# A change to a kernel

A Trainium2 kernel in raw Bass. Each change is traced through the code before it is run; then its result is given, and at the end why.

## The inputs

From the reference program:

~~~python
kernel_name = 'mk_xattn_seq_d1_seqx_r4_0bd340'
~~~

The reference program's inputs, by name, type and shape:

~~~text
x: float32 [8, 112, 256]
ctx_1024: float32 [8, 375, 256]
L0_xattn_W_qkv: float32 [768, 256]
L0_xattn_b_qkv: float32 [768]
L0_xattn_W_o: float32 [256, 256]
L0_xattn_b_o: float32 [256]
L0_xattn_ln_gamma: float32 [256]
L0_xattn_ln_beta: float32 [256]
~~~

## The kernel

This version passes the check below. Parts that the changes do not touch are left out, as marked.

~~~python
from contextlib import ExitStack
import numpy as np
import concourse.bass as bass
from concourse import mybir
F32 = mybir.dt.float32
F32R = mybir.dt.float32r
ACT = mybir.ActivationFunctionType
ALU = mybir.AluOpType
AX_X = mybir.AxisListType.X
B, Q, KV, D, H, DK = 8, 112, 375, 256, 16, 16
EPS = 1e-5
PART = 128
EC = D // PART
NC = 3
KC = KV // NC
KVP = KV + 1
NP = H // 2
NG = H // 4
UNITS = NG * NC
GB = 3
VW = DK + 1
SIDES = 2 * DK
KROW = NP * KVP
Q_STACKS = ((0, 1), (1, 3), (3, 6), (6, B))
NQ = len(Q_STACKS)
# ... lines 26 to 71 stand in the diff
    _i, _u = divmod(_n, UNITS)
    MAX_HEADS.append(range(_h, min(B * H, _h + (FIRST_HEADS[_i] if _i < len(FIRST_HEADS) else HEADS)[_u])))
assert MAX_HEADS[-1].stop == B * H
def build(nc, x_nat, xT, ctxT, wT, woT, b_cols, bv_cols, b_o, gamma, beta, out):
    ctx = ExitStack()
    with ctx:
        def sb(name, shape, dt=F32):
            return ctx.enter_context(nc.sbuf_tensor(name, shape, dt))
        def sem(name):
            return ctx.enter_context(nc.semaphore(name))
# ... lines 82 to 95 left out
        q_hl = sb("q_hl", [PART, 2, 2, GB, Q], F32R)
        q_stack = [sb(f"q_stack{k}", [PART, 2, NP, b1 - b0, Q], F32R) for k, (b0, b1) in enumerate(Q_STACKS)]
        x_hl = (q_stack[3][:, :, :, :, :].rearrange("p s a b q -> p (s a b q)")[:, 0:2 * EC * B * Q]
                .rearrange("p (s e n) -> p s e n", s=2, e=EC))
        v_sb = [sb(f"v_sb{i}", [PART, NC, H, VW]) for i in range(VR)]
        ident = sb("ident", [PART, PART])
        bqk = sb("bqk", [PART, 4])
        bv = sb("bv", [PART, EC])
        bo_rows = sb("bo_rows", [Q, D])
# ... lines 105 to 116 stand in the diff
        z = [sb(f"z{i}", [Q, D]) for i in range(2)]
        stats = sb("stats", [Q, 6])
        mv = [sb(f"mv{i}", [Q, 2]) for i in range(2)]
        var_eps = sb("var_eps", [Q, 1])
        minus_half = sb("minus_half", [Q, 1])
        rstd = sb("rstd", [Q, 1])
        yo = [sb(f"yo{i}", [Q, D]) for i in range(2)]
# ... lines 124 to 129 left out
        bqk_in, bv_in, const_in, xb_in = sem("bqk_in"), sem("bv_in"), sem("const_in"), sem("xb_in")
        w_in = [sem(f"w_in{k}") for k in range(3)]
        x_in = [sem(f"x_in{g}") for g in range(NQ)]
        c_in = [sem(f"c_in{i}") for i in range(2)]
        q_in = [[sem(f"q_in{k}_{side}") for side in range(2)] for k in range(NQ)]
        k_in = [[sem(f"k_in{i}_{t}") for t in range(2)] for i in range(3)]
        shift_in = [sem(f"shift_in{i}") for i in range(2)]
        half_in = [sem(f"half_in{t}") for t in range(2)]
        stored = [sem(f"stored{i}") for i in range(2)]
        w_hi, w_lo, wv_lo, x_hi, x_lo = sem("w_hi"), sem("w_lo"), sem("wv_lo"), sem("x_hi"), sem("x_lo")
        c_hi, c_lo, c_pad = sem("c_hi"), sem("c_lo"), sem("c_pad")
        ident_clear, ident_ready = sem("ident_clear"), sem("ident_ready")
        pv_clear = sem("pv_clear")
        k_ones = [sem(f"k_ones{i}") for i in range(3)]
        q_clear = [sem(f"q_clear{k}") for k in range(NQ)]
        v_ones, bv_ready = sem("v_ones"), sem("bv_ready")
        m_full = [sem(f"m_full{i}") for i in range(len(JOBS))]
        q_hi, q_lo, k_hi, k_lo = sem("q_hi"), sem("q_lo"), sem("k_hi"), sem("k_lo")
# ... lines 148 to 154 stand in the diff
        bias_ready, xb_ready = sem("bias_ready"), sem("xb_ready")
        z_ready, stats_ready, mv_ready = sem("z_ready"), sem("stats_ready"), sem("mv_ready")
        half_ready, var_ready = sem("half_ready"), sem("var_ready")
        half_taken, half_norm, half_normT = sem("half_taken"), sem("half_norm"), sem("half_normT")
        last_scaled, last_ready = sem("last_scaled"), sem("last_ready")
        rstd_ready, y_ready, y_scaled, yo_ready = sem("rstd_ready"), sem("y_ready"), sem("y_scaled"), sem("yo_ready")
        W_ORDER = (1, 0, 2)
        WIDE = UNITS * (B - 2) + HALF
# ... lines 163 to 168 left out
        def q_stack_of(b):
            return [b0 <= b < b1 for b0, b1 in Q_STACKS].index(True)
        def m_job(*job):
            m = [job in jobs for jobs in JOBS].index(True)
            return m, JOBS[m].index(job)
# ... lines 174 to 180 stand in the diff
            "OT": lambda b: (o_norm_ready, b + 1),
            "ONT": lambda b: (o_normT_ready, b + 1),
            "OUT": lambda b: (z_ready, b + 1),
            "OT_HALF": lambda k: (half_norm, k + 1),
            "ONT_HALF": lambda k: (half_normT, k + 1),
        }
        def wait_full(eng, *job):
            m, n = m_job(*job)
            eng.wait_ge(m_full[m], n + 1)
            return m_bank[m]
# ... lines 191 to 198 left out
        def stack_q(queue, k, side):
            n = Q_STACKS[k][1] - Q_STACKS[k][0]
            queue.wait_ge(q_hi, 2 * k + 2)
            queue.wait_ge(q_lo, 2 * k + 2)
            queue.wait_ge(q_clear[k], 1)
            for slot, part in enumerate((0, 0, 1)):
                first = SPREAD * DK * side + slot
                to = q_stack[k][first:first + SPREAD * (DK - 1) + 1:SPREAD, side, :, :, :]
                at = 64 * side
                queue.dma_start(
                    to.rearrange("d a b q -> d a (b q)").bitcast(F32),
                    q_parts(k)[at:at + 64, part, :, 0:n, :].rearrange("r t b q -> r t (b q)").bitcast(F32)
                ).then_inc(q_in[k][side], 16)
        block = ctx.enter_context(nc.Block())
        @block.sync
        def _(sp):
# ... lines 215 to 217 left out
            def load_x(k):
                sp.dma_start(x_raw[:, :, q_rows(k)], xsrc[:, :, q_rows(k)]).then_inc(x_in[k], 16)
            def load_context(b):
                if b >= 2:
                    sp.wait_ge(c_lo, b - 1)
                sp.dma_start(c_raw[b % 2][:, :, 0:KV], csrc[:, :, b, :]).then_inc(c_in[b % 2], 16)
            def load_w(k):
                sp.dma_start(w_raw[:, :, k * D:(k + 1) * D], wsrc[:, :, k * D:(k + 1) * D]).then_inc(w_in[k], 16)
# ... lines 226 to 229 left out
            load_context(1)
            load_x(1)
            load_x(2)
            load_x(3)
            load_context(2)
            def stack_k(b, t):
# ... lines 236 to 242 stand in the diff
                    last = SPREAD * (SIDES - 1) + slot
                    sp.dma_start(
                        k_stack[b % 3][slot:last + 1:SPREAD, HP * t:HP * (t + 1), :].rearrange("r a n -> r (a n)")
                        .bitcast(F32),
                        k_hl[b % 2][:, part, t, :].bitcast(F32)).then_inc(k_in[b % 3][t], 16)
            def store(b):
                if b < B - 1:
                    sp.wait_ge(yo_ready, b + 1)
                else:
                    sp.wait_ge(last_ready, 1)
                sp.dma_start(out[b], yo[b % 2][:, :]).then_inc(stored[b % 2], 16)
            stack_k(0, 0)
            stack_q(sp, 0, 0)
            stack_k(0, 1)
            load_context(3)
            for t in range(2):
# ... lines 259 to 280 stand in the diff
        @block.gpsimd
        def _(pool):
            nc.gpsimd.memset(q_stack[0][:].bitcast(F32), 0.0).then_inc(q_clear[0], 1)
            nc.gpsimd.memset(k_stack[0][:].bitcast(F32), 1.0).then_inc(k_ones[0], 1)
            nc.gpsimd.memset(k_stack[1][:].bitcast(F32), 1.0).then_inc(k_ones[1], 1)
            at = slice(2 * D, 3 * D)
            pool.wait_ge(w_hi, W_ORDER.index(2) + 1)
            nc.gpsimd.tensor_tensor(w_hl[1][:, :, at], w_raw[:, :, at], w_hl[0][:, :, at].bitcast(F32),
                                    op=ALU.subtract).then_inc(wv_lo, 1)
# ... lines 290 to 295 left out
            nc.gpsimd.memset(q_stack[1][:].bitcast(F32), 0.0).then_inc(q_clear[1], 1)
            def context_lo(b):
                pool.wait_ge(c_hi, b + 1)
                nc.gpsimd.tensor_tensor(c_hl[b % 2][:, 1, :, :], c_raw[b % 2][:, :, :],
                                        c_hl[b % 2][:, 0, :, :].bitcast(F32), op=ALU.subtract).then_inc(c_lo, 1)
            pool.wait_ge(c_lo, 2)
            context_lo(2)
            nc.gpsimd.memset(k_stack[2][:].bitcast(F32), 1.0).then_inc(k_ones[2], 1)
            pool.wait_ge(x_lo, 2)
            for k in range(2, NQ):
                pool.wait_ge(x_hi, k + 1)
# ... lines 307 to 313 stand in the diff
            for tile, source in ((bo_rows, b_o), (g_rows, gamma), (be_rows, beta)):
                pool.dma_start(tile[:], source.partition_broadcast(Q)).then_inc(const_in, 16)
            pool.wait_ge(x_lo, NQ)
            pool.dma_start(xb[:, :, :], x_nat.rearrange("b q d -> q b d")).then_inc(xb_in, 16)
            def clear_q():
                for t in range(2):
                    wait_full(pool, "Q", 3, t)
                for side in range(2):
                    for a in range(NP):
                        last = nc.gpsimd.memset(q_stack[3][:, side, a, :, :].bitcast(F32), 0.0)
                last.then_inc(q_clear[3], 1)
            def subtract_k(b, t):
# ... lines 326 to 335 stand in the diff
            def inverse_deviation(b):
                pool.wait_ge(mv_ready, b + 1)
                if b < B - 1:
# ... lines 339 to 343 left out
            def scale_rows(b):
# ... lines 345 to 347 left out
                nc.gpsimd.tensor_scalar(yo[b % 2][:, :], z[b % 2][:, :], mv[b % 2][:, 0:1], rstd[:, 0:1],
                                        op0=ALU.subtract, op1=ALU.mult).then_inc(y_ready, 1)
                pool.wait_ge(y_ready, b + 1)
                nc.gpsimd.tensor_tensor(yo[b % 2][:, :], yo[b % 2][:, :], g_rows[:, :],
                                        op=ALU.mult).then_inc(y_scaled, 1)
# ... lines 353 to 372 stand in the diff
        @block.scalar
        def _(act):
            wsrc = wT.rearrange("(e p) n -> p e n", p=PART)
            def load_w(k):
                act.dma_start(w_raw[:, :, k * D:(k + 1) * D], wsrc[:, :, k * D:(k + 1) * D]).then_inc(w_in[k], 16)
# ... lines 378 to 382 left out
            def w_hi_part(k):
                act.wait_ge(w_in[k], 16)
                nc.scalar.copy(w_hl[0][:, :, k * D:(k + 1) * D], w_raw[:, :, k * D:(k + 1) * D]).then_inc(w_hi, 1)
            def context_hi(b):
                act.wait_ge(c_in[b % 2], 16 * (b // 2 + 1))
# ... lines 388 to 394 stand in the diff
                if k >= 2:
                    for side in range(2):
                        act.wait_ge(q_in[k - 1][side], 48)
                n = Q_STACKS[k][1] - Q_STACKS[k][0]
                nc.scalar.activation(q_parts(k)[:, 0, t, 0:n, :],
                                     src[:, 0:q_width(k)].rearrange("p (b q) -> p b q", b=n),
                                     ACT.Identity,
                                     bias=bqk[:, t:t + 1]).then_inc(q_hi, 1)
            def k_hi_part(b, t):
                src = wait_full(act, "K", b, t)
                if b >= 2:
                    act.wait_ge(k_in[(b - 2) % 3][t], 48 * ((b - 2) // 3 + 1))
                nc.scalar.activation(k_hl[b % 2][:, 0, t, :], src[:, 0:KVP], ACT.Identity,
                                     bias=bqk[:, 2 + t:3 + t]).then_inc(k_hi, 1)
            def take_k(b, t):
                src = wait_full(act, "K", b, t)
                if b > AHEAD:
                    act.wait_ge(k_lo, 2 * (b - 1) + t + 1)
                nc.scalar.activation(k_full[:, t, :], src[:, 0:KVP], ACT.Identity,
                                     bias=bqk[:, 2 + t:3 + t]).then_inc(k_taken, 1)
                act.wait_ge(k_taken, 2 * (b - AHEAD) + t + 1)
                act.wait_ge(k_in[(b - 2) % 3][t], 48 * ((b - 2) // 3 + 1))
                nc.scalar.copy(k_hl[b % 2][:, 0, t, :], k_full[:, t, :]).then_inc(k_hi, 1)
            def v_part(b, n):
                src = wait_full(act, "V", b, n)
                if b >= VR:
                    act.wait_ge(pv_done, NG * (b - VR + 1))
                else:
                    act.wait_ge(v_ones, b + 1)
                c0, chunks = (0, 2) if n == 0 else (2, 1)
                nc.scalar.copy(v_sb[b % VR][0:KC, c0:c0 + chunks, :, 0:DK],
                               src[0:KC, 0:chunks * D].rearrange("p (c h d) -> p c h d", c=chunks, h=H)
                               ).then_inc(v_ready, 1)
# ... lines 428 to 438 left out
            for n in range(2):
                v_part(0, n)
            x_hi_part(1)
            for t in range(2):
                k_hi_part(1, t)
            context_hi(2)
            for t in range(2):
                q_hi_part(1, t)
            v_part(1, 0)
            for k in range(2, NQ):
# ... lines 449 to 468 stand in the diff
                act.wait_ge(pv_done, NG * (b + 1))
                if b >= 2:
                    m, n = m_job("OT", b - 2)
                    act.wait_ge(m_full[m], n + 1)
                nc.scalar.copy(o_raw[b % 2][:, :], pv_bank[:, 0:NG * Q]).then_inc(o_raw_ready, 1)
            def take_half(k):
                b = B - 1
                act.wait_ge(pv_done, NG * b + NG // 2 * (k + 1))
                if k == 0:
                    wait_full(act, "OT", b - 2)
                at = slice(NG // 2 * Q * k, NG // 2 * Q * (k + 1))
                nc.scalar.copy(o_raw[b % 2][:, at], pv_of(b, NG // 2 * k)[:, at]).then_inc(half_taken, 1)
            def take_half_t(k):
                src = wait_full(act, "ONT_HALF", k)
                nc.scalar.copy(o_normT[(B - 1) % 2][:, k, :], src[:, 0:Q]).then_inc(half_normT, 1)
            def take_o_norm_t(b, *job):
                src = wait_full(act, *job)
                if job[0] == "MT":
                    act.wait_ge(shift_ready, job[1] + 2)
                nc.scalar.copy(o_normT[b % 2][:, :, :],
                               src[:, 0:EC * Q].rearrange("p (k q) -> p k q", k=EC)).then_inc(o_normT_ready, 1)
            for i in range(B):
                for u in range(UNITS):
                    n = UNITS * i + u
                    act.wait_ge(st_full, n + 1)
                    if n >= PR:
                        act.wait_ge(pv_done, (n - PR) // NC + 1)
                    nc.scalar.activation(
                        p_tile[0:KC, n % PR, :, :],
                        st_of(n)[0:KC, 0:4 * Q].rearrange("p (j q) -> p j q", j=4),
# ... lines 499 to 529 stand in the diff
            take_half_t(1)
        @block.vector
        def _(dve):
# ... lines 533 to 536 left out
            def x_lo_part(k):
                dve.wait_ge(x_hi, k + 1)
                at = q_rows(k)
                nc.vector.tensor_tensor(x_hl[:, 1, :, at], x_raw[:, :, at], x_hl[:, 0, :, at].bitcast(F32),
                                        op=ALU.subtract).then_inc(x_lo, 1)
            def w_lo_part(k):
                dve.wait_ge(w_hi, W_ORDER.index(k) + 1)
                at = slice(k * D, (k + 1) * D)
                nc.vector.tensor_tensor(w_hl[1][:, :, at], w_raw[:, :, at], w_hl[0][:, :, at].bitcast(F32),
                                        op=ALU.subtract).then_inc(w_lo, 1)
            def context_lo(b):
                dve.wait_ge(c_hi, b + 1)
                nc.vector.tensor_tensor(c_hl[b % 2][:, 1, :, :], c_raw[b % 2][:, :, :],
                                        c_hl[b % 2][:, 0, :, :].bitcast(F32), op=ALU.subtract).then_inc(c_lo, 1)
            def q_lo_part(k, t):
                m, _ = m_job("Q", k, t)
                dve.wait_ge(q_hi, 2 * k + t + 1)
                n = Q_STACKS[k][1] - Q_STACKS[k][0]
                nc.vector.scalar_tensor_tensor(
                    out=q_parts(k)[:, 1, t, 0:n, :],
                    in0=m_bank[m][:, 0:q_width(k)].rearrange("p (b q) -> p b q", b=n),
                    scalar=bqk[:, t:t + 1], in1=q_parts(k)[:, 0, t, 0:n, :].bitcast(F32),
                    op0=ALU.add, op1=ALU.subtract).then_inc(q_lo, 1)
            def k_lo_part(b, t):
                m, _ = m_job("K", b, t)
                dve.wait_ge(k_hi, 2 * b + t + 1)
                nc.vector.scalar_tensor_tensor(
                    out=k_hl[b % 2][:, 1, t, :], in0=m_bank[m][:, 0:KVP], scalar=bqk[:, 2 + t:3 + t],
                    in1=k_hl[b % 2][:, 0, t, :].bitcast(F32), op0=ALU.add, op1=ALU.subtract).then_inc(k_lo, 1)
            def bias_rows():
                src = wait_full(dve, "BIAS")
                dve.wait_ge(const_in, 48)
                nc.vector.tensor_tensor(bo_rows[:, :], src[0:Q, 0:D], bo_rows[:, :], op=ALU.add).then_inc(bias_ready, 1)
# ... lines 570 to 576 left out
            for t in range(2):
                q_lo_part(0, t)
            context_lo(1)
# ... lines 580 to 582 left out
            for t in range(2):
                k_lo_part(1, t)
            def head_max(n):
                b, h = n // H, n % H
# ... lines 587 to 614 stand in the diff
                dve.wait_ge(rden_ready, b + 1)
                nc.vector.tensor_tensor(o_norm[b % 2][:, :, :], src[:, :, 0:DK],
                                        rden[:, :, :].to_broadcast([Q, H, DK]), op=ALU.mult
                                        ).then_inc(o_norm_ready, 1)
            def layer_norm(b):
                src = wait_full(dve, "OUT", b)
                dve.wait_ge(xb_ready, b + 1)
                if b >= 2:
                    dve.wait_ge(y_ready, b - 1)
                nc.vector.tensor_tensor(z[b % 2][:, :], src[0:Q, D:2 * D], xb[:, b, :], op=ALU.add).then_inc(z_ready, 1)
                dve.wait_ge(z_ready, b + 1)
                nc.vector.bn_stats(stats[:, :], z[b % 2][:, :]).then_inc(stats_ready, 1)
                dve.wait_ge(stats_ready, b + 1)
                nc.vector.bn_aggr(mv[b % 2][:, :], stats[:, :]).then_inc(mv_ready, 1)
# ... lines 629 to 631 left out
                    last = nc.vector.tensor_copy(bv_rows[:, e, :], bv[:, e:e + 1].to_broadcast([PART, Q]))
                last.then_inc(bv_ready, 1)
            for n in range(EARLY_HEADS):
# ... lines 635 to 685 stand in the diff
                nc.vector.reciprocal(rden[:, at, :], src[:, :, DK:VW]).then_inc(rden_ready, 1)
                dve.wait_ge(rden_ready, B + k)
                nc.vector.tensor_tensor(o_norm[(B - 1) % 2][:, at, :], src[:, :, 0:DK],
                                        rden[:, at, :].to_broadcast([Q, H // 2, DK]), op=ALU.mult
                                        ).then_inc(half_norm, 1)
            normalise_half(0)
            layer_norm(B - 2)
            normalise_half(1)
            b = B - 1
            last = wait_full(dve, "OUT", b)[0:Q, D:2 * D]
# ... lines 696 to 704 left out
            nc.vector.scalar_tensor_tensor(out=yo[b % 2][:, :], in0=last, scalar=mv[b % 2][:, 0:1],
                                           in1=g_rows[:, :], op0=ALU.subtract, op1=ALU.mult).then_inc(last_scaled, 1)
# ... lines 707 to 711 left out
        def _(pe):
# ... lines 713 to 729 left out
            def q_project(k, t):
                dst, full = claim("Q", k, t)
                project(dst[:, 0:q_width(k)], lambda a, e: w_hl[a][:, e, t * PART:(t + 1) * PART],
                        lambda a, e: x_hl[:, a, e, q_rows(k)],
                        ((x_hi, k + 1), (w_hi, w_split(0))), (x_lo, k + 1), (w_lo, w_split(0))).then_inc(full, 1)
            def k_project(b, t):
                dst, full = claim("K", b, t)
# ... lines 737 to 749 left out
            def scores_for_max(n):
                b, h = n // H, n % H
                if h % (H // 2) == 0:
                    pe.wait_ge(k_in[b % 3][h // (H // 2)], 48 * (b // 3 + 1))
                k = q_stack_of(b)
                if h < 2 and b == Q_STACKS[k][0]:
                    pe.wait_ge(q_in[k][h], 48)
                if n >= MR:
                    pe.wait_ge(max_read, n - MR + 1)
                side = h % 2
                nc.tensor.matmul(mx_bank[n % MR][0:Q, 0:KVP],
                                 q_stack[k][:, side, q_pair(h // 2), b - Q_STACKS[k][0], :],
# ... lines 762 to 776 stand in the diff
                qk = q_stack_of(i)
# ... lines 778 to 784 stand in the diff
                elif n < WIDE + len(wide_ring):
                    pe.wait_ge(max_read, B * H)
                else:
                    pe.wait_ge(exp_done, n - len(wide_ring) + 1)
                for k in range(2):
                    last = nc.tensor.matmul(st_of(n)[0:KC, k * 2 * Q:(k + 1) * 2 * Q],
                                            k_stack[i % 3][:, 2 * g + k, c * KC:(c + 1) * KC],
                                            q_stack[qk][:, :, q_pair(2 * g + k), i - Q_STACKS[qk][0], :], start=True, stop=True)
                last.then_inc(st_full, 1)
            def values(b, g, chunks=range(NC)):
                pe.wait_ge(exp_done, UNITS * b + NC * g + chunks[-1] + 1)
                if g == 0 and chunks[0] == 0:
                    pe.wait_ge(v_ready, 2 * b + 2)
# ... lines 798 to 809 left out
            def transpose_o(b):
                dst, full = claim("OT", b)
                pe.wait_ge(o_raw_ready, b + 1)
                for g in range(NG):
                    last = nc.tensor.transpose(dst[0:Q, g * PART:(g + 1) * PART],
                                               o_raw[b % 2][:, g * Q:(g + 1) * Q], ident[:, :])
                last.then_inc(full, 1)
# ... lines 817 to 823 left out
            def transpose_o_norm(b):
                dst, full = claim("ONT", b)
                norm_columns(dst, b).then_inc(full, 1)
            def out_project(b):
                dst, full = claim("OUT", b)
                pe.wait_ge(o_normT_ready, b + 1)
                for k in range(EC):
                    last = nc.tensor.matmul(dst[0:Q, D:2 * D], o_normT[b % 2][:, k, :], wo[:, k, :],
                                            start=(k == 0), stop=(k == EC - 1))
                last.then_inc(full, 1)
            def transpose_half(k):
                dst, full = claim("OT_HALF", k)
# ... lines 836 to 841 left out
            def residual():
                dst, _ = claim("OUT", B - 1)
                pe.wait_ge(max_read, B * H)
                pe.wait_ge(xb_ready, B)
                nc.tensor.matmul(dst[0:Q, D:2 * D], ident[0:Q, 0:Q], xb[:, B - 1, :], start=True, stop=False)
            def transpose_norm_half(k):
                dst, full = claim("ONT_HALF", k)
                pe.wait_ge(half_norm, k + 1)
                flat = o_norm[(B - 1) % 2][:, :, :].rearrange("q h d -> q (h d)")
                nc.tensor.transpose(dst[:, 0:Q], flat[:, k * PART:(k + 1) * PART], ident[0:Q, 0:Q]).then_inc(full, 1)
# ... lines 852 to 858 left out
            def bias_of_values():
                pe.wait_ge(bv_ready, 1)
                dst, full = claim("BIAS")
# ... lines 862 to 885 left out
            pe.wait_ge(v_ready, 4)
            pe.wait_ge(pv_clear, 1)
            for i in range(B):
                for u in range(UNITS):
# ... lines 890 to 898 left out
                            values(*divmod(group, NG))
                    if i == 0:
                        for kind, *at in FIRST_JOBS.get(u, ()):
# ... lines 902 to 923 stand in the diff
                        transpose_o_norm(B - 2)
                    if u == UNITS - 1 and i == B - 1:
                        transpose_half(0)
# ... lines 927 to 936 stand in the diff
            transpose_norm_half(0)
            values(B - 1, NG - 1, range(NC - 1))
            values(B - 1, NG - 1, range(NC - 1, NC))
# ... lines 940 to 972 left out
~~~

## The check

Each version is built for the chip and then run in the instruction-level simulator with its race detector on. The run must end, and the outputs must be finite and agree with the reference within bounds. A version can fail by a data race, a semaphore race, a deadlock, NaN or inf, wrong values, a read of memory that it has not written, or a refusal by the build. The simulator fills memory that was never written with NaN and refuses most reads of bytes that still belong to an earlier tile. The race detector takes semaphore waits and drains, with what follows from them, as order. Queue order serves between TensorE's matmuls and transposes, except in the row-tile case below; on another engine it does not order a compute instruction's write after an earlier compute instruction's read, whatever the distance. It also counts as data races, when nothing orders them, two engines on one PSUM bank and 32-partition quadrant, reads included; two matmuls from different row tiles of one tiling mode into one bank and quadrant; and two Pool instructions in which different Q7 cores both read or both write the same 16 partitions, the cores being counted from each operand's start partition. A wait on an engine's compute instruction covers its earlier compute instructions. Most reads of SBUF or PSUM bytes last written under another tensor's name are refused, padding included.

## Change 1, to the kernel above

~~~diff
--- before.py
+++ after.py
@@ -26,46 +26,45 @@
 HP = NP // 2
 SPREAD = PART // SIDES
 PRODUCTS = ((0, 0), (0, 1), (1, 0))
-AHEAD = 3
+AHEAD = 2
 VR = AHEAD + 1
 PR = 3 * NC
 MR = 3
-U_OUT, U_OT, U_BIAS, U_Q = 2, 6, 1, 2
-U_K = (3, 5)
-U_V = ((11, 11, 11), (11, 11, 11), (10, 11, 9))
+U_OUT, U_OT, U_BIAS, U_Q = 2, 6, 1, 1
+U_K = ((4, 6), (3, 5))
+U_V = ((9, 10, 11), (10, 11, 9))
 HALF = UNITS // 2
-NORM_WITH = {3: 0, 4: 1, 5: 2, 6: 4, 7: 5}
-U_MT = (11, 11, 8, 8, 8, 8, 7)
-U_NEGATE = (10, 10, 7, 7, 7, 7, 6)
+NORM_WITH = {3: 0, 4: 1, 5: 2, 6: 3, 7: 5}
+U_MT = (10, 8, 8, 8, 8, 8, 8)
 EARLY_HEADS = 14
-EARLY_JOBS = {1: ("Q", 1, 0), 3: ("Q", 1, 1), 5: ("V", 1, 0), 7: ("V", 1, 1), 9: ("MT", 0, 0), 10: ("V", 1, 2),
-              11: ("K", 2, 0), 13: ("K", 2, 1)}
-FIRST_JOBS = {1: (("MT", 0, 1), ("V", 2, 0)), 2: (("V", 2, 1),), 3: (("V", 2, 2),), 4: (("Q", 2, 0),), 5: (("Q", 2, 1),)}
-FIRST_K = (6, 8)
+EARLY_JOBS = {1: ("Q", 1, 0), 3: ("Q", 1, 1), 5: ("V", 1, 0), 7: ("V", 1, 1), 9: ("MT", 0, 0), 10: ("V", 1, 2)}
+FIRST_JOBS = {1: (("MT", 0, 1),), 7: (("Q", 2, 0),), 8: (("Q", 2, 1),)}
 S0_JOBS = [("Q", 0, 0), ("K", 1, 0), ("V", 1, 0), ("MT", 0, 0)]
 S1_JOBS = [("Q", 0, 1), ("K", 1, 1), ("V", 1, 1)]
-M0_JOBS = [("K", 0, 0), ("V", 0, 0), ("Q", 1, 0), ("K", 2, 0), ("V", 2, 0), ("Q", 2, 0)]
-M1_JOBS = [("K", 0, 1), ("V", 0, 1), ("Q", 1, 1), ("K", 2, 1), ("MT", 0, 1), ("V", 2, 1), ("Q", 2, 1)]
+M0_JOBS = [("K", 0, 0), ("V", 0, 0), ("Q", 1, 0)]
+M1_JOBS = [("K", 0, 1), ("V", 0, 1), ("Q", 1, 1), ("MT", 0, 1)]
 for _i in range(B - AHEAD):
     if _i == 1:
         M1_JOBS.append(("BIAS",))
-    if _i in (1, 2):
-        M1_JOBS.append(("Q", 3, _i - 1))
+    if _i in (2, 3):
+        M0_JOBS.append(("Q", 3, _i - 2))
     if _i >= 3:
         M1_JOBS.append(("OUT", _i - 3))
     M0_JOBS.append(("K", _i + AHEAD, 0))
     M1_JOBS.append(("K", _i + AHEAD, 1))
+    if _i == 0:
+        M0_JOBS.append(("Q", 2, 0))
+        M1_JOBS.append(("Q", 2, 1))
     if _i >= 1:
         M1_JOBS.append(("OT", _i - 1))
-    (M1_JOBS if _i < 2 else M0_JOBS).append(("MT", _i + 1))
+    (M1_JOBS if _i == 0 else M0_JOBS).append(("MT", _i + 1))
     M0_JOBS.append(("V", _i + AHEAD, 0))
     M1_JOBS.append(("V", _i + AHEAD, 1))
-M0_JOBS += [("OT", 4), ("MT", 6), ("OT", 5), ("OT", 6), ("OT_HALF", 0), ("ONT_HALF", 0)]
-M1_JOBS += [("OUT", 2), ("ONT", 3), ("OUT", 3), ("OUT", 4), ("MT", 7), ("OUT", 5), ("ONT", 6), ("OUT", 6), ("OT_HALF", 1),
-            ("ONT_HALF", 1)]
+M0_JOBS += [("OT", 5), ("MT", 7), ("OT", 6), ("OT_HALF", 0), ("ONT_HALF", 0)]
+M1_JOBS += [("OUT", 3), ("ONT", 4), ("OUT", 4), ("OUT", 5), ("ONT", 6), ("OUT", 6), ("OT_HALF", 1), ("ONT_HALF", 1)]
 JOBS = (M0_JOBS, M1_JOBS, S0_JOBS, S1_JOBS, [("OUT", B - 1)])
-HEADS = (2, 1, 1, 2, 1, 2, 1, 1, 2, 1, 2, 1)
-FIRST_HEADS = ((2, 1, 2, 2, 2, 2, 2, 2, 2, 1, 1, 1), (1, 1, 2, 1, 2, 1, 2, 2, 2, 1, 2, 1), (2, 1, 2, 1, 2, 2, 2, 1, 1, 1, 2, 1))
+HEADS = (2, 2, 2, 1, 2, 1, 2, 1, 1, 1, 1, 0)
+FIRST_HEADS = ((2, 1, 2, 2, 2, 2, 2, 2, 2, 2, 2, 1),)
 MAX_HEADS = []
 for _n in range(B * UNITS):
     _h = MAX_HEADS[-1].stop if MAX_HEADS else EARLY_HEADS
@@ -105,12 +104,10 @@
         g_rows = sb("g_rows", [Q, D])
         be_rows = sb("be_rows", [Q, D])
         mx = [sb(f"mx{i}", [Q, 2, NP]) for i in range(2)]
-        neg_m = [sb(f"neg_m{i}", [Q, 2, 2, NP], F32R) for i in range(2)]
-        shift = [sb(f"shift{i}", [2 * 2 * NP, Q], F32R) for i in range(2)]
+        shift = [sb(f"shift{i}", [2 * NP, 2, Q], F32R) for i in range(2)]
         o_raw = [sb(f"o_raw{i}", [PART, NG * Q]) for i in range(2)]
         bv_rows = o_raw[1][:, 0:EC * Q].rearrange("p (e q) -> p e q", e=EC)
-        neg_half = [sb(f"neg_half{t}", [Q, 2, 2, HP], F32R) for t in range(2)]
-        shift_half = [sb(f"shift_half{t}", [2 * NP, Q], F32R) for t in range(2)]
+        shift_half = [sb(f"shift_half{t}", [NP, 2, Q], F32R) for t in range(2)]
         rden = sb("rden", [Q, H, 1])
         o_norm = [sb(f"o_norm{i}", [Q, H, DK]) for i in range(2)]
         o_normT = [sb(f"o_normT{i}", [PART, EC, Q]) for i in range(2)]
@@ -148,7 +145,7 @@
         k_taken = sem("k_taken")
         v_ready = sem("v_ready")
         max_full, max_read = sem("max_full"), sem("max_read")
-        neg_hi, neg_ready, shift_ready = sem("neg_hi"), sem("neg_ready"), sem("shift_ready")
+        shift_hi, shift_ready = sem("shift_hi"), sem("shift_ready")
         st_full, exp_done, pv_done = sem("st_full"), sem("exp_done"), sem("pv_done")
         o_raw_ready, rden_ready = sem("o_raw_ready"), sem("rden_ready")
         o_norm_ready, o_normT_ready = sem("o_norm_ready"), sem("o_normT_ready")
@@ -174,7 +171,7 @@
         last_read = {
             "Q": lambda k, t: (q_lo, 2 * k + t + 1),
             "K": lambda b, t: (k_lo, 2 * b + t + 1) if b < AHEAD else (k_taken, 2 * (b - AHEAD) + t + 1),
-            "V": lambda b, n: (v_ready, 2 * b + n + 1),
+            "V": lambda b, n: (v_ready, 2 * b + 1 + (n if b <= AHEAD else 1 - n)),
             "BIAS": lambda: (bias_ready, 1),
             "MT": lambda b, *half: ((o_normT_ready, NORM_WITH[b] + 1) if b in NORM_WITH else
                                     (shift_ready, half[0] + 1 if b == 0 else b + 2)),
@@ -236,7 +233,7 @@
                 sp.wait_ge(k_hi, 2 * b + t + 1)
                 sp.wait_ge(k_lo, 2 * b + t + 1)
                 if b >= 3:
-                    sp.wait_ge(st_full, UNITS * (b - 3) + UNITS // 2 * (t + 1))
+                    sp.wait_ge(st_full, UNITS * (b - 2))
                 else:
                     sp.wait_ge(k_ones[b], 1)
                 for slot, part in enumerate((0, 1, 0)):
@@ -259,22 +256,31 @@
                 stack_k(1, t)
             for side in range(2):
                 stack_q(sp, 1, side)
-            for t in range(2):
-                stack_k(2, t)
-            load_context(4)
+            def stack_shift(b):
+                k = q_stack_of(b)
+                to = q_stack[k][:, :, :, b - Q_STACKS[k][0], :].rearrange("p s a q -> p (s a) q")
+                sp.wait_ge(shift_ready, b + 2)
+                for part in range(2):
+                    row = SPREAD * (part + 1) - 1
+                    sp.dma_start(to[row:row + 1, :, :].bitcast(F32),
+                                 shift[b % 2][:, part, :].bitcast(F32)).then_inc(shift_in[b % 2], 16)
             for i in range(B):
-                if i >= 1 and i + AHEAD - 1 < B:
-                    stack_k(i + AHEAD - 1, 1)
                 if i + AHEAD + 2 < B:
                     load_context(i + AHEAD + 2)
-                if i in (1, 3):
+                if i == 4:
                     for side in range(2):
-                        stack_q(sp, 2 if i == 1 else 3, side)
-                if 3 <= i <= 5:
+                        stack_q(sp, 3, side)
+                if i + AHEAD < B:
+                    for t in range(2):
+                        stack_k(i + AHEAD, t)
+                if i + 1 < B:
+                    stack_shift(i + 1)
+                if i == 0:
+                    for side in range(2):
+                        stack_q(sp, 2, side)
+                if i >= 3:
                     store(i - 3)
-                if i + AHEAD < B:
-                    stack_k(i + AHEAD, 0)
-            for b in range(3, B):
+            for b in range(B - 3, B):
                 store(b)
             for i in range(2):
                 sp.wait_ge(stored[i], 16 * (B // 2))
@@ -307,7 +313,6 @@
                 at = q_rows(k)
                 nc.gpsimd.tensor_tensor(x_hl[:, 1, :, at], x_raw[:, :, at], x_hl[:, 0, :, at].bitcast(F32),
                                         op=ALU.subtract).then_inc(x_lo, 1)
-            context_lo(3)
             nc.gpsimd.memset(q_stack[2][:].bitcast(F32), 0.0).then_inc(q_clear[2], 1)
             for tile, source in ((bv, bv_cols), (wo, woT.rearrange("(e p) n -> p e n", p=PART))):
                 pool.dma_start(tile[:], source).then_inc(bv_in, 16)
@@ -326,10 +331,10 @@
                 pool.wait_ge(k_hi, 2 * b + t + 1)
                 nc.gpsimd.tensor_tensor(k_hl[b % 2][:, 1, t, :], k_full[:, t, :], k_hl[b % 2][:, 0, t, :].bitcast(F32),
                                         op=ALU.subtract).then_inc(k_lo, 1)
-            def bias_into_x():
+            def bias_into_x(half):
                 pool.wait_ge(bias_ready, 1)
                 pool.wait_ge(xb_in, 16)
-                for b in range(B):
+                for b in range(B // 2 * half, B // 2 * (half + 1)):
                     nc.gpsimd.tensor_tensor(xb[:, b, :], xb[:, b, :], bo_rows[:, :], op=ALU.add).then_inc(xb_ready, 1)
             pool.wait_ge(const_in, 48)
             pool.wait_ge(half_ready, 1)
@@ -353,20 +358,21 @@
                 pool.wait_ge(y_scaled, b + 1)
                 nc.gpsimd.tensor_tensor(yo[b % 2][:, :], yo[b % 2][:, :], be_rows[:, :],
                                         op=ALU.add).then_inc(yo_ready, 1)
-            for i in range(B):
-                if 3 <= i <= 5:
+            for i in range(B - AHEAD):
+                if i >= 1 and i + AHEAD + 1 < B:
+                    context_lo(i + AHEAD + 1)
+                for t in range(2):
+                    subtract_k(i + AHEAD, t)
+                if i == 0:
+                    context_lo(AHEAD + 1)
+                if i in (1, 2):
+                    bias_into_x(i - 1)
+                if i == 3:
+                    clear_q()
+                if i >= 3:
                     inverse_deviation(i - 3)
                     scale_rows(i - 3)
-                if i + AHEAD + 1 < B:
-                    context_lo(i + AHEAD + 1)
-                if i == 1:
-                    bias_into_x()
-                if i + AHEAD < B:
-                    for t in range(2):
-                        subtract_k(i + AHEAD, t)
-                if i == 2:
-                    clear_q()
-            for b in range(3, B - 1):
+            for b in range(B - AHEAD - 3, B - 1):
                 inverse_deviation(b)
                 scale_rows(b)
             inverse_deviation(B - 1)
@@ -388,7 +394,7 @@
                 if b < 2:
                     act.wait_ge(c_pad, b + 1)
                 else:
-                    wait_full(act, "V", b - 2, 1)
+                    wait_full(act, "V", b - 2, 1 if b - 2 <= AHEAD else 0)
                 nc.scalar.copy(c_hl[b % 2][:, 0, :, :], c_raw[b % 2][:, :, :]).then_inc(c_hi, 1)
             def q_hi_part(k, t):
                 src = wait_full(act, "Q", k, t)
@@ -449,20 +455,13 @@
                 x_hi_part(k)
             def stack_shift_half(t):
                 act.wait_ge(shift_ready, t + 1)
-                for side in range(2):
-                    act.dma_start(q_stack[0][SPREAD - 1:2 * SPREAD:SPREAD, side, t:NP:2, 0, :].bitcast(F32),
-                                  shift_half[t][NP * side:NP * (side + 1), :].bitcast(F32)).then_inc(half_in[t], 16)
-            def stack_shift(b):
-                k = q_stack_of(b)
-                act.wait_ge(shift_ready, b + 2)
-                act.dma_start(q_stack[k][SPREAD - 1:2 * SPREAD:SPREAD, :, :, b - Q_STACKS[k][0], :]
-                              .rearrange("l s a q -> l (s a) q").bitcast(F32),
-                              shift[b % 2][:, :].bitcast(F32)).then_inc(shift_in[b % 2], 16)
+                to = q_stack[0][:, :, :, 0, :].rearrange("p s a q -> p (s a) q")
+                for part in range(2):
+                    row = SPREAD * (part + 1) - 1
+                    act.dma_start(to[row:row + 1, t:2 * NP:2, :].bitcast(F32),
+                                  shift_half[t][:, part, :].bitcast(F32)).then_inc(half_in[t], 16)
             stack_shift_half(0)
             v_part(1, 1)
-            context_hi(3)
-            for t in range(2):
-                k_hi_part(2, t)
             act.wait_ge(w_lo, 2)
             act.wait_ge(wv_lo, 1)
             def take_o(b):
@@ -499,31 +498,28 @@
                         ACT.Exp, scale=float(DK) ** -0.5).then_inc(exp_done, 1)
                     if u == 1 and i == 0:
                         stack_shift_half(1)
-                    if u in (2, 3) and i == 0:
-                        v_part(2, u - 2)
-                    if u in (4, 5) and i == 0:
-                        q_hi_part(2, u - 4)
-                    if u == U_Q and i in (1, 2):
-                        q_hi_part(3, i - 1)
+                    if u == U_Q and i in (2, 3):
+                        q_hi_part(3, i - 2)
                     if u == (1 if i < B - 1 else 3) and i >= 1:
                         take_o(i - 1)
                     if u == (6 if i == 0 else 2) and i + AHEAD + 1 < B:
                         context_hi(i + AHEAD + 1)
-                    if u in (FIRST_K if i == 0 else U_K) and i + AHEAD < B:
-                        take_k(i + AHEAD, (FIRST_K if i == 0 else U_K).index(u))
+                    if u in U_K[min(i, 1)] and i + AHEAD < B:
+                        take_k(i + AHEAD, U_K[min(i, 1)].index(u))
+                    if u in (7, 8) and i == 0:
+                        q_hi_part(2, u - 7)
                     if i + 1 < B and u == min(U_MT[i] + 1, UNITS - 1):
-                        stack_shift(i + 1)
                         if i + 1 in NORM_WITH:
                             take_o_norm_t(NORM_WITH[i + 1], "MT", i + 1)
-                    if u == 5 and i == 5:
-                        take_o_norm_t(3, "ONT", 3)
+                    if u == 4 and i == 6:
+                        take_o_norm_t(4, "ONT", 4)
                     if u == 8 and i == B - 1:
                         take_o_norm_t(B - 2, "ONT", B - 2)
                     if u == 9 and i == B - 1:
                         take_half(0)
                     if i + AHEAD < B:
                         for n in range(2):
-                            if u == U_V[min(i, 2)][n + 1]:
+                            if u == U_V[min(i, 1)][n + 1]:
                                 v_part(i + AHEAD, n)
             take_half_t(0)
             take_half(1)
@@ -587,28 +583,18 @@
                 dve.wait_ge(max_full, n + 1)
                 nc.vector.tensor_reduce(mx[b % 2][:, h % 2, q_pair(h // 2):q_pair(h // 2) + 1], mx_bank[n % MR][0:Q, 0:KV],
                                         axis=AX_X, op=ALU.max, negate=True).then_inc(max_read, 1)
-            def negate_half(t):
-                dve.wait_ge(max_read, H // 2 * (t + 1))
-                src = mx[0][:, :, t:NP:2]
-                hi = neg_half[t][:, :, 0, :]
-                nc.vector.tensor_tensor(hi, src, src, op=ALU.max).then_inc(neg_hi, 1)
-                dve.wait_ge(neg_hi, t + 1)
-                nc.vector.tensor_tensor(neg_half[t][:, :, 1, :], src, hi.bitcast(F32), op=ALU.subtract).then_inc(neg_ready, 1)
-            def negate(b):
-                dve.wait_ge(max_read, H * (b + 1))
-                hi = neg_m[b % 2][:, 0, :, :]
-                nc.vector.tensor_tensor(hi, mx[b % 2][:, :, :], mx[b % 2][:, :, :], op=ALU.max).then_inc(neg_hi, 1)
-                dve.wait_ge(neg_hi, b + 2)
-                nc.vector.tensor_tensor(neg_m[b % 2][:, 1, :, :], mx[b % 2][:, :, :], hi.bitcast(F32),
-                                        op=ALU.subtract).then_inc(neg_ready, 1)
+            def split_shift(src, to, n):
+                nc.vector.tensor_copy(to[:, 0, :], src).then_inc(shift_hi, 1)
+                dve.wait_ge(shift_hi, n)
+                nc.vector.tensor_tensor(to[:, 1, :], src, to[:, 0, :].bitcast(F32), op=ALU.subtract).then_inc(shift_ready, 1)
             def take_shift_half(t):
                 src = wait_full(dve, "MT", 0, t)
-                nc.vector.tensor_copy(shift_half[t][:, :], src[0:2 * NP, 0:Q]).then_inc(shift_ready, 1)
+                split_shift(src[0:NP, 0:Q], shift_half[t], t + 1)
             def take_shift(b):
                 src = wait_full(dve, "MT", b)
                 if b >= 3:
-                    dve.wait_ge(shift_in[b % 2], 16 * ((b - 1) // 2))
-                nc.vector.tensor_copy(shift[b % 2][:, :], src[0:2 * 2 * NP, D:D + Q]).then_inc(shift_ready, 1)
+                    dve.wait_ge(shift_in[b % 2], 32 * ((b - 1) // 2))
+                split_shift(src[0:2 * NP, D:D + Q], shift[b % 2], b + 2)
             def normalise(b):
                 src = wait_full(dve, "OT", b)[0:Q, :].rearrange("p (h c) -> p h c", h=H)
                 nc.vector.reciprocal(rden[:, :, :], src[:, :, DK:VW]).then_inc(rden_ready, 1)
@@ -635,51 +621,40 @@
                 head_max(n)
                 if n - 4 in range(2):
                     q_lo_part(1, n - 4)
-                if n == H // 2 - 1:
-                    negate_half(0)
                 if n == H // 2 + 1:
                     take_shift_half(0)
-                if n == 12:
-                    k_lo_part(2, 0)
             for i in range(B):
                 for u in range(UNITS):
                     heads = MAX_HEADS[UNITS * i + u]
                     for n in heads[:1]:
                         head_max(n)
-                    if u == 0 and i == 0:
-                        k_lo_part(2, 1)
                     if u == 1 and i == 0:
                         take_shift_half(1)
-                    if u in (5, 6) and i == 0:
-                        q_lo_part(2, u - 5)
-                    if u == U_Q + 1 and i in (1, 2):
-                        q_lo_part(3, i - 1)
+                    if u in (8, 9) and i == 0:
+                        q_lo_part(2, u - 8)
+                    if u == U_Q + 1 and i in (2, 3):
+                        q_lo_part(3, i - 2)
                     if u == 0 and i == 1:
                         take_bv()
                     if u == U_BIAS and i == 1:
                         bias_rows()
-                    if u == U_OUT and 3 <= i <= 5:
-                        layer_norm(i - 3)
-                    if i + 1 < B and u == U_NEGATE[i]:
-                        negate(i + 1)
+                    if u == U_OUT and i >= 3:
+                        layer_norm(i - 3 if i < B - 1 else B - 3)
                     if i + 1 < B and u == U_MT[i]:
                         take_shift(i + 1)
-                    if u == U_OT and 1 <= i <= 4:
+                    if u == U_OT and 1 <= i <= 5:
                         normalise(i - 1)
-                    if u == 4 and i in (5, 6):
-                        normalise(i - 1)
+                    if u == 4 and i == 6:
+                        normalise(5)
+                    if u == 6 and i == 6:
+                        layer_norm(4)
                     if u == 5 and i == B - 1:
                         normalise(B - 2)
-                    if u == 7 and i == 5:
-                        layer_norm(3)
-                    if u == 10 and i in (5, 6):
-                        layer_norm(i - 1)
-                    if u == 5 and i == B - 2:
+                    if u == 8 and i == B - 2:
+                        dve.wait_ge(max_read, B * H)
                         nc.vector.memset(mx_bank[2][:, :], 0.0).then_inc(pv_clear, 1)
                     for n in heads[1:]:
                         head_max(n)
-                    if u == 0 and i == 0:
-                        negate_half(1)
             def normalise_half(k):
                 src = wait_full(dve, "OT_HALF", k)[0:Q, 0:H // 2 * PART // 4].rearrange("p (h c) -> p h c", h=H // 2)
                 at = slice(H // 2 * k, H // 2 * (k + 1))
@@ -762,15 +737,15 @@
                                  k_stack[b % 3][:, h // 2, :], start=True, stop=True).then_inc(max_full, 1)
             def transpose_max_half(t):
                 dst, full = claim("MT", 0, t)
-                pe.wait_ge(neg_ready, t + 1)
-                nc.tensor.transpose(dst[0:2 * NP, 0:Q], neg_half[t][:, :, :, :].rearrange("q s l a -> q (s l a)").bitcast(F32),
+                pe.wait_ge(max_read, H // 2 * (t + 1))
+                nc.tensor.transpose(dst[0:NP, 0:Q], mx[0][:, :, :].rearrange("q s a -> q (s a)")[:, t:2 * NP:2],
                                     ident[0:Q, 0:Q]).then_inc(full, 1)
             def transpose_max(b):
                 dst, full = claim("MT", b)
-                pe.wait_ge(neg_ready, b + 2)
+                pe.wait_ge(max_read, H * (b + 1))
                 if b in NORM_WITH:
                     norm_columns(dst, NORM_WITH[b])
-                nc.tensor.transpose(dst[0:2 * 2 * NP, D:D + Q], neg_m[b % 2][:, :, :, :].rearrange("q l s a -> q (l s a)").bitcast(F32),
+                nc.tensor.transpose(dst[0:2 * NP, D:D + Q], mx[b % 2][:, :, :].rearrange("q s a -> q (s a)"),
                                     ident[0:Q, 0:Q]).then_inc(full, 1)
             def shifted_scores(i, u):
                 n, g, c = UNITS * i + u, u // NC, u % NC
@@ -778,7 +753,7 @@
                 if i == 0 and u % HALF == 0:
                     pe.wait_ge(half_in[u // HALF], 32)
                 if i >= 1 and u == 0:
-                    pe.wait_ge(shift_in[i % 2], 16 * ((i + 1) // 2))
+                    pe.wait_ge(shift_in[i % 2], 32 * ((i + 1) // 2))
                 if n < WIDE + 2:
                     if n >= 2:
                         pe.wait_ge(exp_done, n - 1)
@@ -902,22 +877,22 @@
                             projects[kind](*at)
                     if u == U_BIAS and i == 1:
                         bias_of_values()
-                    if u == U_Q and i in (1, 2):
-                        q_project(3, i - 1)
-                    if u == U_OUT and 3 <= i <= 5:
-                        out_project(i - 3)
-                    if u == U_OT and 1 <= i <= 4:
+                    if u == U_Q and i in (2, 3):
+                        q_project(3, i - 2)
+                    if u == U_OUT and i >= 3:
+                        out_project(i - 3 if i < B - 1 else B - 3)
+                    if u == U_OT and 1 <= i <= 5:
                         transpose_o(i - 1)
-                    if u == 4 and i in (5, 6):
-                        transpose_o(i - 1)
-                    if u == 4 and i == 5:
-                        transpose_o_norm(3)
+                    if u == 3 and i == 6:
+                        transpose_o_norm(4)
+                    if u == 4 and i == 6:
+                        transpose_o(5)
+                    if u == 6 and i == 6:
+                        out_project(4)
                     if i + 1 < B and u == U_MT[i]:
                         transpose_max(i + 1)
-                    if u == 7 and i == 5:
-                        out_project(3)
-                    if u == 10 and i >= 5:
-                        out_project(i - 1)
+                    if u == 10 and i == B - 1:
+                        out_project(B - 2)
                     if u == 5 and i == B - 1:
                         transpose_o(B - 2)
                     if u == 8 and i == B - 1:
@@ -927,10 +902,10 @@
                         residual()
                     if i + AHEAD < B:
                         for t in range(2):
-                            if u == (FIRST_K if i == 0 else U_K)[t]:
+                            if u == U_K[min(i, 1)][t]:
                                 k_project(i + AHEAD, t)
                         for c in range(NC):
-                            if u == U_V[min(i, 2)][c]:
+                            if u == U_V[min(i, 1)][c]:
                                 v_project(i + AHEAD, c)
                     for h in heads[1:]:
                         scores_for_max(h)
~~~

### Trace

1. Hunks in order.
- Constants: AHEAD 3→2 (VR=3), new unit schedules and JOBS lists, HEADS, FIRST_HEADS.
- Buffers: neg_m and neg_half removed; shift [16,2,Q], shift_half [8,2,Q].
- Semaphores: neg_hi and neg_ready out, shift_hi in.
- last_read "V": count swapped for b>AHEAD.
- stack_k: coarser st_full wait.
- SP: stack_shift moves here with two DMAs; loop reordered.
- Pool: early context_lo(3) removed; bias_into_x split; loop reordered.
- ACT: context_hi wait, stack_shift_half, prologue trimmed, loop units.
- DVE: negate removed, split_shift added, prologue trimmed, loop units, pv_clear memset.
- PE: transposes read mx directly; shift_in count 32; loop units.

2. Head schedule. FIRST_HEADS sums to 22, so i=0 ends at 36. HEADS sums to 16, with prefix sums 2,4,6,7,9,10,12,13,14,15,16,16. Iteration i≥1 starts at 20+16i; i=6 starts at 116 and reaches 128 at u=6, so the assert holds. transpose_max(i+1) waits for max_read≥16(i+2). For i=0 at u=10 that is 32, and 33 heads are done by u=9. For i≥1 at u=8 it is 12 heads into the iteration, done by u=6. No stall.

3. mx reuse. Can head_max of batch b+2 overwrite mx[b%2] before the PE transpose of b reads it? `take_shift(b)` waits on that transpose's full count at iteration b-1. Batch b+2 heads start at 16b+32, reached in iteration b, later in the DVE stream. For b=0: take_shift_half(1) runs at i=0, u=1; head 32 comes at u=9. Closed by `wait_full(dve, "MT", b)`.

4. First half transpose. It waits for max_read≥8 and reads flattened (s a) columns 0,2,…,14. Heads 8 and up write column q_pair(h//2) meanwhile. The removed `negate_half` read `t:NP:2` after the same count, which implies pairs 0–3 sit on even columns and pairs 4–7 on odd ones; NP=8 is even, so parity survives flattening. q_pair itself is left out. MT 0 1 waits for 16; heads 14 and 15 are at i=0, u=0. No printed overlap.

5. split_shift. shift_hi and shift_ready counts: halves give 1 and 2, batch b gives b+2, matching `n`. Both reads of the PSUM source are on DVE, and shift_ready fires on the second, which last_read "MT" uses. For NORM_WITH batches ACT waits `shift_ready, job[1] + 2` before reading the bank. One PSUM input and one SBUF input at partition 0 are legal.

6. Shift DMAs. SPREAD=4, so rows 3 and 7 receive parts 0 and 1. A [16,Q] source fills one partition's (s a) q, 1792 elements each side; the half form moves 8×112. Slots 0–2 use rows 4d+0..2, so rows 3 and 7 are free. Two DMAs give 32: b=1→32, b=3→64 on shift_in[1]; PE waits `32 * ((i + 1) // 2)`, DVE for b=3 waits 32. half_in stays 32.

7. Shift DMA against q_clear. stack_shift(3) into q_stack[2] follows stack_q(2) at i=0, which waits q_clear[2]. stack_shift(6), at SP i=5, follows stack_q(3) at i=4. q_stack[1] likewise. stack_shift(b) waits for shift_ready, which follows all maxima of b, so PE's max reads of that batch are done.

8. PSUM job order, PE against the lists. i=0: MT01 u1, K2 u4 and u6, Q2 u7 and u8, V(2,0) chunks u9, then u10 issues transpose_max(1) before v_project(2,1), V(2,1) at u11. M0: K20, Q20, V20; M1: MT01, K21, Q21, MT1, V21. Matches. For i≥1, U_V=(10,11,9): chunk 2 at u9, ACT takes n=1 at u9 and n=0 at u11, hence v_ready 2b+1 for n=1 and 2b+2 for n=0, as the new lambda says. M1 at i=3: OUT0 u2, K u5, OT2 u6, V u9; M0: Q31 u1, K u3, MT4 u8, V u10. i=6: OUT3 u2, ONT4 u3, OT5 u4, OUT4 u6, MT7 u8. i=7: OUT5, OT6, ONT6, OUT6. All agree with the tails. ONT4 needs normalise(4), at i=5 u6; MT7 needs normalise(5), at i=6 u4.

9. context_hi's V wait. For b-2≤2 the last job is n=1; for later batches n=0 finishes last at u11. context_hi(3) at i=0 u6 waits V(1,1); context_hi(i+3) waits V(i+1), done in iteration i-1. Correct. Pool order of context_lo is 2, 3 (after subtract_k(2)), 4 to 7. load_context(4) at SP i=0 waits c_lo≥3, from context_lo(2), and precedes stack_k(2). load_context(i+4) waits c_lo≥i+3, from context_lo(i+2), made in Pool iteration i-1. No cycle.

10. K path for b=2. It now goes through take_k: k_taken 1, 2; k_in[0] wait 48; `b > AHEAD` skips the k_full wait only at first use. k_lo order: 0,1 on DVE, then Pool from 5. Can Pool's increment 5 precede DVE's 3 and 4? subtract_k(2,0) waits k_hi≥5, which follows K(2,0) on PE at u4, after max_full/max_read chains past DVE's k_lo_part(1,*), since PE waits max_read for n≥MR. Ordered. k_stack timing: stack_k(i+2) waits st_full≥12i, available. Batch 2 heads start at i=0 u9 (head 32 at u=9 second head), after K20 u4; head 40 is at i=1 u2. For i≥1, batch i+2 starts 12 heads in, u=7; K(i+2,0) is taken at u3. stack_k(i+2,1) follows take at u5. SP then blocks on stack_shift(i+1), u8, then proceeds. Live.

11. Q stacking. stack_q(2) follows stack_shift(1), and needs q_lo≥6 (i=0 u9). Batch 3 heads begin at i=1 u7. q_hi_part(3,0) at i=2 waits q_in[2]; met. clear_q at Pool i=3 waits Q(3,1), PE i=3 u1. stack_q(3) at SP i=4 start; batch 6 heads start at i=4 u7. It precedes stack_k(6); fine. SP i=3 store(0) needs scale_rows(0), Pool i=3, after layer_norm(0) at u2. xb_ready: halves at Pool i=1, 2, before i=3; bias_ready at i=1 u1. Pool i=1 waits on it after subtract_k(3), no cycle.

12. Tail counts. Pool loop i=0..5 handles b=0..2, then range(3,7). SP stores 0..4, then 5..7. DVE layer norms: 0–3 at i=3..6, 4 at i=6 u6, 5 at i=7 u2, 6 in the epilogue. `y_ready, b - 1` for b=4 needs scale_rows(2), Pool i=5; met. normalise order 0–4, 5, 6. o_norm reuse: normalise(5) overwrites the slot read by MT6's norm_columns(3), which DVE waited on in take_shift(6); normalise(6) follows ONT4, ordered through PE's later OT6. normalise(2) follows MT3 (norm 0) only if u8 of i=2 precedes i=3 u6; yes. o_normT reuse: take(b) after OUT(b-2): norm 2 at MT5 (i=4 u8) follows OUT0; norm 5 at MT7 follows OUT3; ONT4 follows OUT2; PE order covers these.

13. pv_clear memset. At i=6 u8 DVE waits max_read≥128, its own last reduce at u6, before writing mx_bank[2]. Ordered. WIDE=78 is i=6 u6; the scores at n=80 wait max_read≥128, n=80 being u8. Does PE write st_of(80) into mx_bank[2] while DVE clears it? wide_ring, pv_of and the second pv_clear wait are left out, so this is not decided.

14. v_sb with VR=3. v_part(b≥3) waits pv_done≥4(b-2): v_part(3,1) at i=1 u9 needs batch 0's values, which take_o(0) needed at u1. take_o(5) of o_raw waits OT(3). Space shrinks.

15. Forecast. No printed line yields a fault; the counts, job lists and swapped V order agree throughout. The riskiest new access is PE reading mx in place, closed by `pe.wait_ge(max_read, ...)` and `wait_full(dve, "MT", b)`. Left-out bank mapping carries the residual risk. A pass is expected.

Verdict before the run: it passes the check (chance of passing: 66 in 100).

### Result

The version passed the check. It also gave the right result on a Trainium2 chip.

## Why change 1 passed

A near version failed with a data race:

~~~text
RaceCondition: Single-core race (core 0)
WRITE(mx_bank2) without proper synchronization with prior op READ(mx_bank2) which is DVE instruction #193, but this WRITE is only synchronized with DVE instructions through #190.
Prior Instruction I-1349 : DVE TensorReduce wait:S[max_full]>=126 out=[dt.float32@mx1_set+13:[[16, 112], [1, 1]]] in=[dt.float32@mx_bank2_set:[[512, 112], [1, 375]]] op=AluOpType.max axis=AxisListType.X negate=True  update:S[max_read]++1
Current Instruction I-1350 : DVE Memset out=[dt.float32@mx_bank2_set:[[512, 128], [1, 512]]] mode=Const constant=0  update:S[pv_clear]++1
  F
~~~

From that version to this one:

~~~diff
--- before.py
+++ after.py
@@ -651,5 +651,6 @@
                     if u == 5 and i == B - 1:
                         normalise(B - 2)
-                    if u == 5 and i == B - 2:
+                    if u == 8 and i == B - 2:
+                        dve.wait_ge(max_read, B * H)
                         nc.vector.memset(mx_bank[2][:, :], 0.0).then_inc(pv_clear, 1)
                     for n in heads[1:]:
~~~

The tightest place is the `pv_clear` memset of `mx_bank[2]`, which must follow VectorE's last read of that bank. The deciding rule is the check's own: outside TensorE, queue order does not order a compute instruction's write after an earlier compute instruction's read, while a wait on an engine's compute instruction covers its earlier compute instructions.

With the new `HEADS`, iteration 6 starts at head 116 and head 125 falls at u=5. Since 125 % 3 = 2, it is the last reduce to read `mx_bank[2]`. It is I-1349 in the message, waiting for `max_full` ≥ 126. The near version kept `if u == 5 and i == B - 2`, so the memset I-1350 came straight behind it with no wait.

The original kernel had the same memset at u=5. There head 125 fell at u=3, and `normalise(5)` at u=4 waited on `rden_ready`, which covered it.

The passing version moves the memset to u=8 behind `dve.wait_ge(max_read, B * H)`, a count of 128 that includes head 125. The waits on `z_ready` at u=6 and `shift_hi` at u=8 would likely also cover it (not run). Whether the unordered pair harms a chip was not run.

The trace in hindsight. Step 13 decided it: it closed the memset on `dve.wait_ge(max_read, B * H)`, the line the near version lacks. Step 15 ranked the `mx` transposes as riskiest, whereas the near run points at the memset. Step 4 inferred the parity of the left-out `q_pair`; the message's `mx1_set+13` for head 125 gives `q_pair(6)` = 5, odd as inferred. Step 13 rested on left-out `wide_ring` and `pv_of` and guessed at a second `pv_clear` wait. The pass settles its open doubt: no score matmul races the clear of `mx_bank[2]`.

To carry over. When a schedule change moves the last read of a PSUM bank, recount which instruction now precedes the same engine's later clear of that bank. Check that a semaphore wait covering that read stands between them, since the race detector does not accept queue order there.
